# A change to a kernel

A Trainium2 kernel in raw Bass. Each change is traced through the code before it is run; then its result is given, and at the end why.

## The inputs

The reference program's inputs, by name, type and shape:

~~~text
L0_attn_hidden_states: float32 [4, 256, 512]
L0_attn_Wqkv: float32 [512, 544]
L0_attn_Wo: float32 [512, 512]
L0_ffn_router_w: float32 [512, 16]
L0_ffn_router_b: float32 [16]
L0_ffn_router_bias: float32 [16]
L0_ffn_ew1: float32 [16, 512, 128]
L0_ffn_eb1: float32 [16, 128]
L0_ffn_ew2: float32 [16, 512, 128]
L0_ffn_eb2: float32 [16, 128]
L0_ffn_ew3: float32 [16, 128, 512]
L0_ffn_eb3: float32 [16, 512]
L0_ffn_sw1: float32 [512, 256]
L0_ffn_sb1: float32 [256]
L0_ffn_sw2: float32 [512, 256]
L0_ffn_sb2: float32 [256]
L0_ffn_sw3: float32 [256, 512]
L0_ffn_sb3: float32 [512]
~~~

## The kernel

This version passes the check below. Parts that the changes do not touch are left out, as marked.

~~~python
from contextlib import ExitStack
import numpy as np
import concourse.bass as bass
from concourse import mybir
from concourse.alu_op_type import AluOpType as ALU
F32 = mybir.dt.float32
BF16 = mybir.dt.bfloat16
I32 = mybir.dt.int32
U32 = mybir.dt.uint32
ACT = mybir.ActivationFunctionType
AX_X = mybir.AxisListType.X
ds = bass.ds
P = 128
BATCH, SEQ, DIM = 4, 256, 512
TOKENS = BATCH * SEQ
NT = TOKENS // P
KC = DIM // P
E, GROUPS, INTER = 16, 4, 128
# ... lines 19 to 23 left out
EG = 4
# ... lines 25 to 27 left out
LAST = LEAD
# ... lines 29 to 32 left out
HEADS, HD = 32, 16
QT = SEQ // P
# ... lines 35 to 41 left out
R_REST = SPREAD * HD
# ... lines 43 to 58 left out
def shape_constants():
# ... lines 60 to 75 left out
    pos = np.arange(SEQ, dtype=np.float64)
    rows_q = np.concatenate([
        np.broadcast_to(bf16_parts(slopes)[:, :, None], (3, HEADS, SEQ)),
        bf16_parts(-slopes[:, None] * pos[None, :])])
    at = np.arange(SEQ)
    steps = [(t, n) for t in range(QT) for n in range(1, STEPS + 1)]
    step_q = np.stack([np.where((at // P == t) & (at % P // STEP < n), NEG, 0.0) for t, n in steps])
    step_k = np.stack([(at // P == t) & (at % P // STEP == n) for t, n in steps])
    rows_q = np.concatenate([rows_q, np.broadcast_to(step_q[:, None, :], (len(steps), HEADS, SEQ))]).astype(np.float32)
    rows_k = np.concatenate([np.tile(pos, (3, 1)), np.ones((3, SEQ)), step_k, np.ones((3, SEQ))])
    rows_k = np.repeat(rows_k[:, None, :], BATCH, 1).astype(np.float32)
    return {"const_f": const_f, "const_b": const_b, "rows_q": np.ascontiguousarray(rows_q), "rows_k": rows_k}
def build(nc, x_in, wqkv_in, wo_in, rw_in, rb_in, rbias_in, ew1, eb1, ew2, eb2, ew3, eb3,
          sw1, sb1, sw2, sb2, sw3, sb3, const_f, const_b, rows_q, rows_k, out):
    with ExitStack() as ctx:
        def sb(name, shape, dt=F32):
            return ctx.enter_context(nc.sbuf_tensor(name, shape, dt))
        sems = {}
        def sem(name):
            if name not in sems:
                sems[name] = ctx.enter_context(nc.semaphore(name))
            return sems[name]
        xn_dram = nc.dram_tensor("xn_dram", (TOKENS, DIM), F32).ap()
# ... lines 99 to 104 stand in the diff
        w3 = sb("w3", [P, E, DIM])
        turns = sb("turns", [P, KC * (DIM + 2 * HD)])
        sw12 = turns[:, 0:KC * 2 * SHARED].rearrange("p (c f) -> p c f", c=KC)
        wkv = turns[:, KC * 2 * SHARED:].rearrange("p (c f) -> p c f", c=KC)
        turns2 = sb("turns2", [P, KC * DIM])
        sw3s = turns2[:, 0:SHARED // P * DIM].rearrange("p (c d) -> p c d", d=DIM)
        wo = turns2[:].rearrange("p (c d) -> p c d", d=DIM)
        xg_first = turns2[:, SHARED // P * DIM:].rearrange("p (c d) -> p c d", d=DIM)
        rw = sb("rw", [P, KC, 2 * E])
        cf = sb("cf", [P, C_END])
        cb = sb("cb", [P, B_END], BF16)
        eb = sb("eb", [E, 2 * INTER])
        wj = sb("wj", [P, 2, KC, 2 * INTER])
        wq = wj[:].rearrange("p a c f -> p (a c f)").rearrange("p (c f) -> p c f", c=KC)
        shb = sb("shb", [P, 2, SHARED // P])
        e3x = sb("e3x", [GROWS, DIM], BF16)
        rbc = sb("rbc", [P, 2, E])
        neghalf = sb("neghalf", [P, NT])
        mark = sb("mark", [P, 1 + E // EG])
# ... lines 124 to 135 left out
        arena = sb("arena", [P, WORDS])
        used = {"ffn": 0, "att": 0}
        def view(kind, shape, dt=F32, at=None):
            n = int(np.prod(shape[1:]))
            words = n if dt != BF16 else (n + 1) // 2
            if at is None:
                at = used[kind]
                used[kind] += words
                assert used[kind] <= WORDS, (kind, used[kind])
            v = arena[0:shape[0], at:at + words]
            if dt != F32:
                v = v.bitcast(dt)
            if len(shape) == 2:
                return v
            names = "abcd"[:len(shape) - 1]
            return v.rearrange(f"p ({' '.join(names)}) -> p {' '.join(names)}",
                               **{c: s for c, s in zip(names, shape[1:])})
        xn = view("ffn", [P, NT, DIM])
        yg = view("ffn", [P, NT, CHOICES, DIM], at=0)
# ... lines 155 to 161 left out
        early = used["ffn"]
# ... lines 163 to 165 left out
        xg_at = used["ffn"]
        xg = view("ffn", [P, 2, DIM])
        xgT = view("ffn", [P, 2, KC, P])
        onehot_p = view("ffn", [P, CHOICES * NT, P], BF16, at=xg_at)
        onehot_j = view("ffn", [P, CHOICES * NT, 2, JP], BF16, at=xg_at + CHOICES * NT * P // 2)
        jcmp = view("ffn", [E, JP, E], at=xg_at + CHOICES * NT * P // 2 + CHOICES * NT * JP)
# ... lines 172 to 187 left out
        gate = view("ffn", [P, NT, E])
        grest = view("ffn", [P, NT, E])
        gparts = view("ffn", [P, NT, GROWS], BF16)
        cnt = view("ffn", [P, 4, E])
        cnti = view("ffn", [P, E], I32)
        slot = view("ffn", [P, CHOICES, NT])
        sloti = view("ffn", [P, CHOICES, NT], I32)
        sji = view("ffn", [P, 2, CHOICES * NT], I32)
        sjf = view("ffn", [P, 2, CHOICES * NT])
        listf = view("ffn", [P, JP])
        jexf = view("ffn", [E, JP])
        of_job = view("ffn", [E, JP])
        ebj = view("ffn", [P, 2, JP])
        jex = view("ffn", [1, JP], I32)
        jm = view("ffn", [1, 1], I32)
        later = view("ffn", [1, E // EG - 1])
# ... lines 204 to 209 stand in the diff
        nm = view("att", [P, QT, HEADS])
# ... lines 211 to 222 stand in the diff
        rb = view("att", [P, 2, SEQ], at=pr_at + KC * SEQ)
        qp = view("att", [P, 3, KC, SEQ], BF16, at=pr_at + 2 * 3 * 2 * P)
        def pr_blocks(par, pair):
            return pr[:, par, pair, :].rearrange("p (n h q) -> p n h q", n=3, h=2)
        ps = ctx.enter_context(nc.psum_tensor("ps", [P, 8, 512], F32))
        PS_GU, PS_HT, PS_Y, PS_XT, PS_MISC = 0, 2, 3, 5, 7
        ps_logit = ps[:, PS_MISC, 0:256].rearrange("p (c j e) -> p j c e", c=2, j=NT // 2)[:, :, :, 0:E]
        ps_rank = ps[:, PS_MISC, 256:384].rearrange("p (t e) -> p t e", e=E)
        ps_count = ps[:, PS_MISC, 384:384 + E]
        ps_list = ps[:, PS_MISC, 416:416 + 2 * JP]
        PS_ST, PS_S, PS_O, PS_A = 0, 4, 6, 7
        def z_bank(t):
            return PS_HT if t == 7 else PS_Y + t % 2
        def bc(ap, shape):
            return ap.to_broadcast(shape)
# ... lines 238 to 240 left out
        LN = ((range(0, NT // 2), range(NT // 2, NT)), tuple(range(QT * b, QT * (b + 1)) for b in range(BATCH)))
        ITEMS = (0, 1, None, 2, 3)
        K_RUNS = ((0, 3), (3, 2), (5, 1))
        FIRST_COUNTS = ((1, 2),) * 8 + ((2, 2),) * 2
        def first_heads(b, n):
            i = len(ITEMS) * (b - 2) + n
            at = sum(c for counts in FIRST_COUNTS[:i] for c in counts)
            half = at + FIRST_COUNTS[i][0]
            return range(at, half), range(half, half + FIRST_COUNTS[i][1])
# ... lines 250 to 253 left out
        def at_bank(b, t):
            return PS_S + 1 - t if b + 2 == BATCH else PS_O if b + 1 == BATCH and t == 1 else PS_A
        Q_INS = (16 * (len(QPART) + 1), 16 * len(QPART))
        def experts_in(eng, e, part):
            w = (ew1, ew2)[part]
            eng.dma_start(w12[:, e:e + EG, :, part * INTER:(part + 1) * INTER].rearrange("p e c f -> p (e c) f"),
                          w[e:e + EG].rearrange("e (c p) f -> p (e c) f", p=P)).then_inc(sem(f"ew_in{e // EG}"), 16)
        def k_rows(eng, b):
            eng.dma_start(kT[0:R_REST, b], k_dram[b].rearrange("d r t -> (d r) t")).then_inc(sem(f"q_in{b % 2}0"), 16)
        def ffn_sp(f):
            for t in range(NT):
                nc.sync.wait_ge(sem("xn"), NT * f + t + 1)
                nc.sync.dma_start(xn_dram[t * P:(t + 1) * P, :], xn[:, t, :]).then_inc(sem("xn_out"), 16)
            if f == 1:
                nc.sync.wait_ge(sem("a_wo"), NT)
# ... lines 269 to 277 stand in the diff
                    nc.sync.dma_start(w3[:, e:e + EG, :], ew3[e:e + EG].rearrange("e p d -> p e d")).then_inc(sem(f"ew_in{e // EG}"), 16)
            if f == 0:
                nc.sync.dma_start(wkv, wqkv_in[:, DIM:].rearrange("(c p) n -> p c n", p=P)).then_inc(sem("wqkv_in"), 16)
            nc.sync.wait_ge(sem("jex"), f + 1)
            rest = nc.sync.value_load(jm[:], min_val=JOBS_LEAST // 2 - AHEAD, max_val=JOBS // 2 - AHEAD)
            outs = nc.sync.to_reg(16 * rest + 32)
            nc.sync.wait_ge(sem(f"y_out{f}_1"), outs)
            nc.sync.wait_ge(sem(f"y_out{f}_0"), outs)
            nc.sync.wait_ge(sem("y_end"), 16 * (f + 1))
            def y_rows(tiles):
                for t in tiles:
                    nc.sync.dma_start(yg[:, t], y_dram.rearrange("(c n) d -> n c d", c=CHOICES)[t * P:(t + 1) * P]).then_inc(sem(f"yg{t}"), 16)
            y_rows(range(4))
            if f == 0:
                nc.sync.dma_start(wq, wqkv_in[:, 0:DIM].rearrange("(c p) n -> p c n", p=P)).then_inc(sem("wqkv_in"), 16)
# ... lines 293 to 298 left out
        def att_sp():
            sp = nc.sync
            def outs(b, items=range(len(ITEMS))):
                for n in items:
                    c = ITEMS[n]
                    sp.wait_ge(sem("parts"), len(ITEMS) * b + n + 1)
                    if c is None:
                        for at, count in K_RUNS:
                            sp.dma_start(k_dram[b, :, at:at + count], kp[:, 0:count]).then_inc(sem("k_out"), 16)
                    else:
                        sp.dma_start(q_dram[b, :, c * P:(c + 1) * P, :].rearrange("k p t -> p k t"), qp[:, :, c, :]).then_inc(sem(f"q_out{c}"), 16)
            def q_rows(b, first, last):
                p = b % 2
                for c in range(first // 8, last // 8):
                    sp.wait_ge(sem(f"q_out{c}"), 16 * (b + 1))
                if b >= 2:
                    sp.wait_ge(sem("st_done"), HEADS // 2 * (b - 2) + last // 2)
                for r in range(len(QPART)):
                    sp.dma_start(qside[r:R_REST:SPREAD, p, first:last],
                                 q_dram[b, QPART[r], first * HD:last * HD].rearrange("(h d) t -> d h t", d=HD)
                                 ).then_inc(sem(f"q_in{p}{0 if first == 0 else 1}"), 16)
                if first == 0:
                    sp.wait_ge(sem("k_out"), 16 * len(K_RUNS) * (b + 1))
                    k_rows(sp, b)
            def m_rows(b, half):
                p = b % 2
                heads = slice(half * HEADS // 2, (half + 1) * HEADS // 2)
                rows = [slice(q * HEADS + heads.start, q * HEADS + heads.stop) for q in range(QT)]
                sp.wait_ge(sem("m_parts"), 2 * b + half + 1)
                for q in range(QT):
                    sp.dma_start(m_dram[p, :, rows[q], :].rearrange("k r q -> r k q"), mp[rows[q]]).then_inc(sem("m_out"), 16)
                sp.wait_ge(sem("m_out"), 32 * (2 * b + half + 1))
                for q in range(QT):
                    sp.dma_start(qside[R_MAX:ROWS, p, heads, q * P:(q + 1) * P], m_dram[p, :, rows[q], :]).then_inc(sem(f"m_in{half}"), 16)
            outs(0, (0, 1, 2))
            sp.wait_ge(sem("comb"), NT // 2)
            q_rows(0, 0, HEADS // 2)
            outs(0, (3, 4))
            outs(1, (0, 1))
            q_rows(0, HEADS // 2, HEADS)
            outs(1, (2, 3, 4))
            sp.wait_ge(sem("comb"), NT)
            q_rows(1, 0, HEADS)
            outs(2)
            m_rows(0, 0)
# ... lines 344 to 359 stand in the diff
                odd_in(4 * b + 1)
                if b + 1 < BATCH:
                    m_rows(b + 1, 0)
                sums_of_even(4 * b + 2)
                odd_in(4 * b + 2)
                sums_of_even(4 * b + 3)
                if b + 2 < BATCH:
                    q_rows(b + 2, HEADS // 2, HEADS)
                odd_in(4 * b + 3)
                if b + 1 < BATCH:
                    m_rows(b + 1, 1)
        @block.sync
        def _(sp):
            for n in range(0, NT, 2):
                sp.dma_start(x[:, n:n + 2, :], x_in[n * P:(n + 2) * P, :].rearrange("(t p) d -> p t d", p=P)).then_inc(sem(f"x_in{n // 2}"), 16)
            sp.wait_ge(sem("pool_set"), 1)
            sp.dma_start(rw[:, :, 0:E], rw_in.rearrange("(c p) e -> p c e", p=P)).then_inc(sem("small_in"), 16)
            sp.dma_start(rbc[:, 0, :], rb_in.partition_broadcast(P)).then_inc(sem("small_in"), 16)
            sp.dma_start(rbc[:, 1, :], rbias_in.partition_broadcast(P)).then_inc(sem("small_in"), 16)
            sp.dma_start(shb[:, 0, :], sb1.rearrange("(c p) -> p c", p=P), allow_slow_non_contiguous=True).then_inc(sem("shb_in"), 16)
            sp.dma_start(shb[:, 1, :], sb2.rearrange("(c p) -> p c", p=P), allow_slow_non_contiguous=True).then_inc(sem("shb_in"), 16)
            for n in range(len(EPART)):
                sp.dma_start(e3f[n * E:(n + 1) * E, :], eb3).then_inc(sem("e3_in"), 16)
            sp.dma_start(e3f[len(EPART) * E:, :], sb3.partition_broadcast(len(EPART))).then_inc(sem("e3_in"), 16)
            sp.dma_start(eb[:, 0:INTER], eb1).then_inc(sem("bias_in"), 16)
            sp.dma_start(eb[:, INTER:], eb2).then_inc(sem("bias_in"), 16)
            experts_in(sp, 0, 1)
# ... lines 387 to 389 left out
            for t in range(NT):
                sp.wait_ge(sem("comb"), NT + t + 1)
                sp.dma_start(out[t * P:(t + 1) * P, :], x[:, t, :]).then_inc(sem("stored"), 16)
            sp.wait_ge(sem("stored"), 16 * NT)
        def bias_parts():
# ... lines 395 to 402 left out
            for n in range(2):
                link(pool.tensor_copy(e3x[:], e3f))
                link(pool.tensor_scalar(e3t, e3x[:], cf[0:GROWS, C_PART + n:C_PART + n + 1], None, ALU.mult))
# ... lines 406 to 423 left out
        def ln_rstd(f, n):
            nc.gpsimd.wait_ge(sem("var"), 2 * f + n + 1)
            at = slice(LN[f][n][0], LN[f][n][-1] + 1)
            nc.gpsimd.tensor_tensor(rstd[:, at], varE[:, at], neghalf[:, at], ALU.pow).then_inc(sem("rstd"), 1)
        def ffn_pool(f):
# ... lines 429 to 444 left out
            def scatter(rows, buf, done):
                pool.indirect_dma_start(y_dram, bass.IndirectOffsetOnAxis(ap=rows, axis=0), ysb[:, buf, :], None,
# ... lines 447 to 460 left out
            last = [pool.to_reg(2 * rest + k + 1) for k in range(LAST)]
            for k, done in enumerate(last):
                pool.wait_ge(sem("rowl"), f + 1)
                pool.wait_ge(sem(f"y_sb{f}"), done)
                par = k % 2
                if k == LAST - 1:
                    scatter(rowl[:, k:k + 1], 2, "y_end")
                else:
                    scatter(rowl[:, k:k + 1], par, f"y_out{f}_{par}")
# ... lines 470 to 472 left out
        def att_pool():
            pool = nc.gpsimd
            def parts(b, n):
                c, i = ITEMS[n], len(ITEMS) * b + n
                r, low = (rb[:, i % 2], qp[:, :, c, :]) if c is not None else (rb[0:HD, i % 2], kp)
# ... lines 478 to 515 left out
        def _(pool):
# ... lines 517 to 519 left out
            for g in range(1, E // EG):
# ... lines 521 to 527 left out
        def xnT_copy(f, t):
# ... lines 529 to 531 left out
            nc.scalar.copy(xnT[:, t].rearrange("p c q -> p (c q)"), ps[:, xn_bank(f, t), :]).then_inc(sem("xnT"), 1)
        def ffn_act(f):
# ... lines 534 to 547 left out
            act.copy(lgT[:], ps[:, PS_XT, 0:2 * P]).then_inc(sem("lgT"), 1)
            act.wait_ge(sem("lg"), f + 1)
            act.activation(t16[:].rearrange("p t e -> p (t e)"), lg[:].rearrange("p t e -> p (t e)"), ACT.Exp).then_inc(sem("rexp"), 1)
            def shared(first, last):
                for t in range(first, last):
                    if t == 4 + f:
                        for n in range(2):
                            act.wait_ge(sem("gt"), 2 * f + n + 1)
                            act.copy(gateT[:, 4 * n:4 * n + 4, :].rearrange("e t q -> e (t q)"), ps[0:GROWS, PS_XT + n, :]).then_inc(sem("gateT"), 1)
# ... lines 557 to 564 left out
            if f == 0:
                act.wait_ge(sem("need"), 1)
                counts = [act.value_load(need[0:1, g - 1:g], min_val=1, max_val=49) for g in range(1, E // EG)]
            shared(FIRST - 1, FIRST)
            if f == 0:
                act.wait_ge(sem("ew_in0"), 48)
                for g in range(1, E // EG):
                    act.wait_ge(sem(f"ew_in{g}"), counts[g - 1])
            def gather_copy(j, par):
                act.wait_ge(sem(f"xgt{f}"), j + 1)
                act.copy(xgT[:, par].rearrange("p c q -> p (c q)"), ps[:, PS_XT + par, :]).then_inc(sem(f"xgT{f}"), 1)
            def silu(j, par):
                act.wait_ge(sem(f"gu{f}"), j + 1)
                act.activation(sg[:, par, 0:INTER], ps[:, PS_GU + par, 0:P], ACT.Silu, bias=ebj[:, 0, ds(j, 1)]).then_inc(sem(f"silu{f}"), 1)
            def weights_copy(j, par, e):
                if not (type(j) is int and j < 2):
                    act.wait_ge(sem(f"gu{f}"), j - 1)
                act.copy(wj[:, par].rearrange("p c f -> p (c f)"), w12[:, ds(e, 1)].rearrange("p a c f -> p (a c f)")).then_inc(sem(f"wj{f}"), 1)
# ... lines 583 to 585 left out
            act.copy(ebj[:].rearrange("p n j -> p (n j)"), ps[:, PS_HT, 0:2 * JP]).then_inc(sem("ebj"), 1)
# ... lines 587 to 592 left out
            if f == 0:
                for g in range(1, E // EG):
# ... lines 595 to 607 left out
        def att_act():
            act = nc.scalar
            def xa_copy(b, tiles):
# ... lines 611 to 613 left out
                for t in tiles:
                    act.wait_ge(sem("a_xt"), QT * b + t + 1)
                    act.copy(xaT[b % 2][:, :, t * P:(t + 1) * P],
                             ps[:, xa_bank(b, t), :].rearrange("p (c q) -> p c q", c=KC)).then_inc(sem("a_xaT"), 1)
            def item(b, n):
                c = ITEMS[n]
                if c is None:
                    act.wait_ge(sem("a_k"), b + 1)
                    if b >= 1:
                        act.wait_ge(sem("k_out"), 16 * len(K_RUNS) * b)
                        act.wait_ge(sem("a_v"), b)
                    act.mul(kp[:, 0, :], ps[0:HD, PS_A, 0:SEQ], HD ** -0.5)
                    act.copy(kvT[:], ps[0:2 * HD, PS_A, 0:SEQ]).then_inc(sem("kvT"), 1)
                else:
                    act.wait_ge(sem("a_q"), KC * b + c + 1)
                    if b >= 1:
                        act.wait_ge(sem(f"q_out{c}"), 16 * b)
# ... lines 631 to 641 stand in the diff
                    act.copy(odd[:], ps[:, PS_O, 0:SEQ]).then_inc(sem("oT"), 1)
            def exps(n):
                if n == 0:
                    act.wait_ge(sem("a_q"), KC * BATCH)
                    act.wait_ge(sem("a_k"), BATCH)
                    act.wait_ge(sem("parts"), len(ITEMS) * BATCH)
                if n == 1:
                    for c in range(KC):
                        act.wait_ge(sem(f"q_out{c}"), 16 * BATCH)
                if n >= 2:
                    act.wait_ge(sem("pv"), n - 1)
                for pair in range(2):
                    act.wait_ge(sem("st_done"), 2 * n + pair + 1)
                    bank = PS_ST + 2 * pair
                    act.activation(pr[:, n % 2, pair, :], ps[:, bank:bank + 2, :].rearrange("p a b -> p (a b)")[:, 0:768], ACT.Exp).then_inc(sem("exp"), 1)
            xa_copy(0, (0, 1))
# ... lines 658 to 678 left out
        def _(act):
            act.dma_start(cf[:], const_f).then_inc(sem("cf_in"), 16)
            act.wait_ge(sem("pool_set"), 2)
            act.copy(mark[:, 0:1], neghalf[:, 0:1])
# ... lines 683 to 697 left out
        def ln_stats(f, n):
# ... lines 699 to 708 left out
            at = slice(tiles[0], tiles[-1] + 1)
            dve.tensor_scalar(varE[:, at], mv[:, at, 1], EPS, None, ALU.add).then_inc(sem("var"), 1)
        def ln_rows(f, t):
            dve = nc.vector
            dve.wait_ge(sem("rstd"), 2 * f + 1 + [t in tiles for tiles in LN[f]].index(True))
            dve.tensor_scalar(xn[:, t, :], x[:, t, :], mv[:, t, 0:1], rstd[:, t:t + 1],
                              ALU.subtract, ALU.mult).then_inc(sem("xn"), 1)
        def ffn_dve(f):
# ... lines 717 to 723 left out
            def shared_h(t):
# ... lines 725 to 729 left out
                dve.scalar_tensor_tensor(out=hidden[t // 2 % 2][:, t % 2, :], in0=ps[:, PS_GU + t % 2, SHARED:],
                                         scalar=shb[:, 1, t % 2:t % 2 + 1], in1=sg[:, t % 2, :],
                                         op0=ALU.add, op1=ALU.mult).then_inc(sem("s_h"), 1)
# ... lines 733 to 762 left out
            def scores():
                dve.wait_ge(sem("rexp"), f + 1)
                link(dve.tensor_reduce(red[:], t16[:], AX_X, ALU.add))
                link(dve.reciprocal(red[:], red[:]))
                link(dve.tensor_tensor(t16[:], t16[:], bc(red[:, :, None], [P, NT, E]), ALU.mult))
                link(dve.tensor_tensor(sc[:], t16[:], bc(rbc[:, 1:2, :], [P, NT, E]), ALU.add))
            def groups(between):
# ... lines 770 to 783 left out
                link(dve.tensor_scalar(keep[:], keep[:], -NEG, NEG, ALU.mult, ALU.add))
# ... lines 785 to 787 left out
            def experts():
# ... lines 789 to 795 left out
                dve.tensor_scalar(hv[:], etop[:, :, 0:CHOICES], 0.5, None, ALU.mult)
# ... lines 797 to 800 left out
            def gates():
                dve.tensor_tensor(t16[:], oh[:, 1], bc(etop[:, :, 1:2], [P, NT, E]), ALU.mult)
                link(dve.tensor_tensor(lg[:], oh[:, 0], bc(etop[:, :, 0:1], [P, NT, E]), ALU.mult))
                dve.tensor_tensor(gate[:], lg[:], t16[:], ALU.add).then_inc(sem("gate"), 1)
            def weights_needed():
                link(dve.tensor_tensor(later[:], iota[0:1, EG:E:EG], bc(jexf[0:1, 2:3], [1, E // EG - 1]), ALU.is_le))
                dve.tensor_scalar(need[:], later[:], 48.0, 1.0, ALU.mult, ALU.add).then_inc(sem("need"), 1)
            def slots(between):
# ... lines 809 to 829 left out
                link(dve.tensor_scalar(cnt[:, 3, :], cnt[:, 3, :], float(P), None, ALU.mult))
                link(dve.tensor_tensor(t16[:], ps_rank, bc(cnt[:, 3:4, :], [P, NT, E]), ALU.add))
                for c in range(CHOICES):
                    ins = dve.tensor_tensor(oh[:, c], oh[:, c], t16[:], ALU.mult)
# ... lines 834 to 844 left out
                link(dve.tensor_scalar(onehot_j[:, :, 0, :], onehot_j[:, :, 1, :], cf[:, C_PIDX:C_PIDX + 1], None, ALU.mult))
                dve.tensor_tensor(onehot_j[:, :, 1, :], onehot_j[:, :, 1, :], bc(cf[:, C_ROW:C_ROW + n, None], [P, n, JP]),
                                  ALU.mult).then_inc(sem("onehot"), 1)
# ... lines 848 to 854 left out
            def shared_x(t):
                dve.wait_ge(sem("s_z"), NT * f + t + 1)
                dve.scalar_tensor_tensor(out=x[:, t, :], in0=ps[:, z_bank(t), :], scalar=0.5, in1=x[:, t, :],
                                         op0=ALU.mult, op1=ALU.add).then_inc(sem("s_x"), 1)
            def pairs_x(t):
# ... lines 860 to 864 left out
                link(dve.scalar_tensor_tensor(out=x[:, t, :], in0=yg[:, t, 0, :], scalar=hv[:, t, 0:1], in1=x[:, t, :],
                                              op0=ALU.mult, op1=ALU.add))
                dve.scalar_tensor_tensor(out=x[:, t, :], in0=yg[:, t, 1, :], scalar=hv[:, t, 1:2], in1=x[:, t, :],
                                         op0=ALU.mult, op1=ALU.add).then_inc(sem("comb"), 1)
            def biases_x(t):
                dve.wait_ge(sem("c"), BIASED * f + t + 1)
                dve.wait_ge(sem("s_x"), NT * f + t + 1)
                dve.scalar_tensor_tensor(out=x[:, t, :], in0=ps[:, PS_XT + t % 2, :], scalar=0.5, in1=x[:, t, :],
                                         op0=ALU.mult, op1=ALU.add).then_inc(sem("biased"), 1)
# ... lines 874 to 900 left out
            def gated(j, par):
                dve.wait_ge(sem(f"silu{f}"), j + 1)
                dve.scalar_tensor_tensor(out=hj[:, par, :], in0=ps[:, PS_GU + par, P:2 * P], scalar=ebj[:, 1, ds(j, 1)], in1=sg[:, par, 0:P],
                                         op0=ALU.add, op1=ALU.mult).then_inc(sem(f"h{f}"), 1)
            def rows_out(j, par, first=False):
                dve.wait_ge(sem(f"y{f}"), j + 1)
                if not first:
                    dve.wait_ge(sem(f"y_out{f}_{par}"), first_stores(j, par))
                dve.tensor_copy(ysb[:, par, :], ps[:, PS_Y + par, :]).then_inc(sem(f"y_sb{f}"), 1)
            def last_rows_out(j, par):
                dve.wait_ge(sem(f"y{f}"), j + 1)
                dve.tensor_copy(ysb[:, 2, :], ps[:, PS_Y + par, :]).then_inc(sem(f"y_sb{f}"), 1)
            def first_stores(j, par):
                return 8 * (j - par)
# ... lines 915 to 960 left out
        def att_norm(b):
# ... lines 962 to 965 left out
            for q in range(QT):
                t = QT * b + q
                dve.tensor_scalar(xa[b % 2][:, q, :], x[:, t, :], mv[:, t, 0:1], rstd[:, t:t + 1],
                                  ALU.subtract, ALU.mult).then_inc(sem("a_xn"), 1)
        def att_dve(pairs_x, shared_h, shared_x):
            dve = nc.vector
            link = link_a
            def rest(b, n):
# ... lines 974 to 976 left out
                if c is None:
                    dve.wait_ge(sem("kvT"), b + 1)
                    dve.scalar_tensor_tensor(out=rb[0:HD, i % 2], in0=kvT[0:HD, :], scalar=HD ** -0.5, in1=kp[:, 0, :],
                                             op0=ALU.mult, op1=ALU.subtract).then_inc(sem("rest"), 1)
                else:
                    dve.wait_ge(sem("q1"), KC * b + c + 1)
                    dve.tensor_tensor(rb[:, i % 2], ps[:, PS_ST + c, 0:SEQ], qp[:, 0, c, :], ALU.subtract).then_inc(sem("rest"), 1)
            def values(b):
                dve.wait_ge(sem("a_v"), b + 1)
                dve.tensor_copy(vv[:, b, :, 1:2 * HD:2], ps[:, PS_A, SEQ:SEQ + QT * 2 * HD].rearrange("p (t d) -> p t d", t=QT)[:, :, HD:]).then_inc(sem("v_in"), 1)
            def maxima(b, h, bank):
                dve.wait_ge(sem("s_done"), HEADS * b + h + 1)
                dve.tensor_reduce(m3[:, h:h + 1, :], ps[:, bank, 0:3 * P].rearrange("p (n k) -> p n k", n=3),
                                  AX_X, ALU.max).then_inc(sem("s_max"), 1)
            def maxima_signed(b, half):
                hs = slice(half * HEADS // 2, (half + 1) * HEADS // 2)
                dve.wait_ge(sem("s_max"), HEADS * b + hs.stop)
                link(dve.tensor_tensor(m3[:, hs, 1], m3[:, hs, 1], m3[:, hs, 2], ALU.max))
                dve.tensor_scalar(nm[:, 0, hs], m3[:, hs, 0], -1.0, None, ALU.mult)
                dve.tensor_scalar(nm[:, 1, hs], m3[:, hs, 1], -1.0, None, ALU.mult).then_inc(sem("m_nm"), 1)
            def maxima_parts(b, half):
                n = 2 * b + half
                dve.wait_ge(sem("m_t"), n + 1)
                if n >= 1:
                    dve.wait_ge(sem("m_out"), 32 * n)
                src = ps[0:QT * HEADS, m_bank(b, half), 0:P]
                link(dve.tensor_copy(mp[:, 0, :], src))
# ... lines 1004 to 1015 stand in the diff
                dve.tensor_tensor(x[:, at, :], ps[:, at_bank(b, t), :], x[:, at, :], ALU.add).then_inc(sem("att_x"), 1)
            def row_stats(t):
                dve.wait_ge(sem("att_x"), t + 1)
                dve.bn_stats(st[:, t, :], x[:, t, :]).then_inc(sem("stats"), 1)
            pairs_x(0)
            pairs_x(1)
            att_stats(0)
            shared_h(7)
            att_norm(0)
            shared_x(6)
            pairs_x(2)
            shared_x(7)
            pairs_x(3)
            att_stats(1)
            dve.memset(nm[:], 0.0)
# ... lines 1031 to 1061 left out
                    for h in late_heads[1:]:
                        maxima(0, h, PS_S + 1 + h % 2)
                    if n == 3:
                        values(b)
                    if (b, n) == (3, 0):
                        maxima_signed(0, 0)
            maxima_signed(0, 1)
            maxima_parts(0, 1)
            for b in range(BATCH):
                more = b + 1 < BATCH
                for q in range(HEADS // 4):
                    n = 8 * b + q
                    if q == 0 and b >= 1:
                        maxima_signed(b, 1)
                    if q == 4 and more:
                        maxima_signed(b + 1, 0)
# ... lines 1078 to 1086 stand in the diff
                    if more:
                        maxima(b + 1, 4 * q + 2, PS_S)
                        maxima(b + 1, 4 * q + 3, PS_S + 1)
                    if q == 0 and b >= 1:
# ... lines 1091 to 1113 stand in the diff
                row_stats(QT * (BATCH - 1) + t)
        @block.vector
        def _(dve):
            att_dve(*ffn_dve(0))
            ffn_dve(1)
        def xn_turn(f, t):
            pe = nc.tensor
            pe.wait_ge(sem("xn"), NT * f + t + 1)
            if t >= 2:
                pe.wait_ge(sem("xnT"), NT * f + t - 1)
            for c in range(KC):
                ins = pe.transpose(ps[:, xn_bank(f, t), c * P:(c + 1) * P], xn[:, t, c * P:(c + 1) * P], ident)
            ins.then_inc(sem("xt"), 1)
        def shared_up(f, t, parts=(0, 1)):
            pe = nc.tensor
            pair, half = t // 2, t % 2
            if t >= 2:
                pe.wait_ge(sem("s_h"), NT * f + t - 1)
            for part in parts:
                cols = slice(part * SHARED + half * P, part * SHARED + half * P + P)
# ... lines 1134 to 1138 left out
        def ffn_pe(f):
# ... lines 1140 to 1235 left out
            def turn(j, par, n):
                first = type(j) is int and j in (2, 3)
                pe.wait_ge(sem(f"xg{f}_{j if first else par}"), n)
                rows = xg_first if first else xg
                for c in range(KC):
                    ins = pe.transpose(ps[:, PS_XT + par, c * P:(c + 1) * P], rows[:, par, c * P:(c + 1) * P], ident)
# ... lines 1242 to 1244 left out
            def up(j, par, before=None):
# ... lines 1246 to 1249 left out
                for n in range(2):
                    o = ps[:, PS_GU + par, n * P:(n + 1) * P]
                    for c in range(KC):
                        ins = pe.matmul(o, wj[:, par, c, n * INTER:(n + 1) * INTER], xgT[:, par, c, :], start=(c == 0), stop=(c == KC - 1))
                ins.then_inc(sem(f"gu{f}"), 1)
            def down(j, par, e, before=None):
# ... lines 1256 to 1258 left out
                pe.matmul(ps[:, PS_Y + par, :], hj[:, par, :], w3[:, ds(e, 1), :], start=True, stop=True).then_inc(sem(f"y{f}"), 1)
# ... lines 1260 to 1294 left out
        def att_pe(shared_down):
# ... lines 1296 to 1304 left out
            def q_product(b, c, chunks=range(KC)):
# ... lines 1306 to 1311 left out
                for k in chunks:
                    ins = pe.matmul(ps[:, PS_ST + c, 0:SEQ], wq[:, k, c * P:(c + 1) * P], xaT[b % 2][:, k, :], start=(k == 0), stop=(k == KC - 1))
                if KC - 1 in chunks:
                    ins.then_inc(sem("a_q"), 1)
            def kv_product(b, chunks=range(KC)):
                if 0 in chunks and b >= 1:
                    pe.wait_ge(sem("v_in"), b)
                for k in chunks:
                    ins = pe.matmul(ps[0:2 * HD, PS_A, 0:SEQ], wkv[:, k, :], xaT[b % 2][:, k, :], start=(k == 0), stop=(k == KC - 1))
                if KC - 1 in chunks:
                    ins.then_inc(sem("a_k"), 1)
            def v_turn(b):
                pe.wait_ge(sem("kvT"), b + 1)
                for q in range(QT):
                    ins = pe.transpose(ps[:, PS_A, SEQ + q * 2 * HD:SEQ + (q + 1) * 2 * HD], kvT[:, q * P:(q + 1) * P], cf[0:2 * HD, C_ID:C_ID + 2 * HD])
# ... lines 1327 to 1350 left out
                          qside[0:ROWS, p, 2 * g:2 * g + 2, :].rearrange("r h (t q) -> r h t q", t=QT), start=True, stop=True)
                pe.matmul(ps[:, bank + 1, 0:2 * P], kT[0:ROWS, b, P:2 * P], qside[0:ROWS, p, 2 * g:2 * g + 2, P:2 * P],
                          start=True, stop=True).then_inc(sem("st_done"), 1)
            def weigh(n):
                b = n // 8
                pe.wait_ge(sem("sel"), 2 * n + 2)
                if n >= 1:
                    pe.wait_ge(sem("oT"), n)
                for k in range(QT):
                    for h in range(4):
                        o = ps[32 * h:32 * h + 32, PS_O, k * P:SEQ].rearrange("p (t q) -> p t q", q=P)
                        ins = pe.matmul(o, vv[:, b, k, 1 - n % 2:1 - n % 2 + 2 * HD], pr_blocks(n % 2, h // 2)[:, k * QT:(k + 1) * QT - k, h % 2, :],
                                        start=(k == 0), stop=True, skip_group_check=True)
                ins.then_inc(sem("pv"), 1)
            def max_turn(b, half):
# ... lines 1366 to 1372 stand in the diff
            def first_scores(heads):
                for h in heads:
                    if h == 0:
                        pe.wait_ge(sem("a_xaT"), QT * 2)
                        pe.wait_ge(sem("rows_in"), 32)
                    scores(0, h, PS_S + 1 + h % 2)
            for t in range(QT):
                xa_turn(0, t)
            shared_down(NT - 1)
            pe.wait_ge(sem("wqkv_in"), 32)
            for b in range(BATCH):
                for n, c in enumerate(ITEMS):
                    product = (lambda chunks: kv_product(b, chunks)) if c is None else (lambda chunks: q_product(b, c, chunks))
                    if b < 2:
                        product(range(KC))
# ... lines 1388 to 1403 left out
            pe.wait_ge(sem("v_in"), BATCH)
            max_turn(0, 1)
            pe.wait_ge(sem("rest"), len(ITEMS) * BATCH)
            for b in range(BATCH):
                more = b + 1 < BATCH
                for q in range(HEADS // 4):
                    n = 8 * b + q
                    if (b, q) == (0, 0):
                        pe.wait_ge(sem("rows1_in"), 16)
                    if (b, q) == (1, 1):
                        pe.wait_ge(sem("wo_in"), 32)
                    if (b, q) == (0, 0):
                        pe.wait_ge(sem("m_parts"), 1)
                    if more:
                        scores(b + 1, 4 * q, PS_S)
# ... lines 1419 to 1424 stand in the diff
                    if more:
                        scores(b + 1, 4 * q + 3, PS_S + 1)
                    if n == 1:
                        pe.wait_ge(sem("s_max"), HEADS)
                    if n >= 1:
                        weigh(n - 1)
                    if q == 0 and b >= 1:
                        if b >= 2:
                            pe.wait_ge(sem("att_x"), QT * (b - 1))
                        max_turn(b, 1)
# ... lines 1435 to 1463 stand in the diff
            weigh(last)
# ... lines 1465 to 1470 stand in the diff
                out_part(BATCH - 1, t, KC - 2)
            xn_turn(1, 4)
            xn_turn(1, 5)
            for t in range(QT):
                out_part(BATCH - 1, t, KC - 1)
            pe.wait_ge(sem("exp"), 2 * 8 * BATCH)
            shared_up(1, 0)
            shared_up(1, 1, (0,))
        @block.tensor
        def _(pe):
            pe.wait_ge(sem("cf_in"), 16)
            att_pe(ffn_pe(0))
            ffn_pe(1)(NT - 1)
_INS = ['L0_attn_hidden_states', 'L0_attn_Wqkv', 'L0_attn_Wo', 'L0_ffn_router_w', 'L0_ffn_router_b', 'L0_ffn_router_bias',
        'L0_ffn_ew1', 'L0_ffn_eb1', 'L0_ffn_ew2', 'L0_ffn_eb2', 'L0_ffn_ew3', 'L0_ffn_eb3',
        'L0_ffn_sw1', 'L0_ffn_sb1', 'L0_ffn_sw2', 'L0_ffn_sb2', 'L0_ffn_sw3', 'L0_ffn_sb3']
def kernel(**inputs):
# ... lines 1488 to 1495 left out
    for name, a in named.items():
# ... lines 1497 to 1499 left out
        args.append(nc.dram_tensor(f"in_{name}_dram", a.shape, _mybir.dt.from_np(a.dtype), kind="ExternalInput").ap())
    args.append(nc.dram_tensor("out_0_dram", (TOKENS, DIM), _mybir.dt.float32, kind="ExternalOutput").ap())
    build(nc, *args)
    r = _run(nc, [arrays], core_ids=[0])
    return r.results[0]["out_0_dram"].reshape(BATCH, SEQ, DIM)
~~~

## The check

Each version is built for the chip and then run in the instruction-level simulator with its race detector on. The run must end, and the outputs must be finite and agree with the reference within bounds. A version can fail by a data race, a semaphore race, a deadlock, NaN or inf, wrong values, a read of memory that it has not written, or a refusal by the build. The simulator fills memory that was never written with NaN and refuses most reads of bytes that still belong to an earlier tile.

## Change 1, to the kernel above

~~~diff
--- before.py
+++ after.py
@@ -99,6 +99,7 @@
         y_dram = nc.dram_tensor("y_dram", (ROWS_Y, DIM), F32).ap()
         q_dram = nc.dram_tensor("q_dram", (BATCH, 3, DIM, SEQ), BF16).ap()
         k_dram = nc.dram_tensor("k_dram", (BATCH, HD, len(KPART), SEQ), BF16).ap()
+        r_dram = nc.dram_tensor("r_dram", (P, SEQ), F32).ap()
         m_dram = nc.dram_tensor("m_dram", (2, 3, QT * HEADS, P), BF16).ap()
         x = sb("x", [P, NT, DIM])
         w12 = sb("w12", [P, E, KC, 2 * INTER])
@@ -204,6 +205,7 @@
         need = view("ffn", [1, E // EG - 1], I32)
         qside = view("att", [P, 2, HEADS, SEQ], BF16)
         kT = view("att", [P, BATCH, SEQ], BF16)
+        kp_at = used["att"]
         kp = view("att", [HD, 3, SEQ], BF16)
         odd = view("att", [P, SEQ])
         m3 = view("att", [P, HEADS, 3])
@@ -211,12 +213,13 @@
         mr = view("att", [QT * HEADS, P])
         mp = view("att", [QT * HEADS, 3, P], BF16)
         vv = view("att", [P, BATCH, QT, 2 * HD + 2])
+        sums = (view("att", [P, SEQ], at=kp_at), view("att", [P, SEQ], at=used["att"]))
         kvT = view("att", [2 * HD, SEQ])
         used["att"] = max(used["att"], early)
         aT = [view("att", [P, KC, SEQ]) for _ in range(2)]
         xa = [a.rearrange("p c t -> p (c t)").rearrange("p (t d) -> p t d", t=QT) for a in aT[::-1]]
         xaT0 = view("att", [P, KC, SEQ])
-        even, sums = xaT0[:, 0:2], xaT0[:, 2:4]
+        inverse = xaT0
         pr_at = used["att"]
         pr = view("att", [P, 2, 2, 3 * 2 * P])
         xaT = (xaT0, view("att", [P, KC, SEQ], at=pr_at))
@@ -269,9 +272,6 @@
                 nc.sync.dma_start(sw3s, sw3.rearrange("(c p) d -> p c d", p=P)).then_inc(sem("wo_in"), 16)
             if f == 0:
                 for e in range(0, E, EG):
-                    if e + EG == E:
-                        for j in range(4):
-                            nc.sync.wait_ge(sem(f"xg0_{j}"), 16)
                     for part in range(2):
                         if e > 0:
                             experts_in(nc.sync, e, part)
@@ -344,16 +344,36 @@
             outs(3)
             m_rows(0, 1)
             def sums_of_even(p):
+                b, c = p // KC, p % KC
+                last = b + 1 == BATCH
                 sp.wait_ge(sem("oT"), 2 * p + 1)
-                sp.dma_start(sums[0::2, p % 2], even[1::2, p % 2]).then_inc(sem(f"even_sums{p % 2}"), 16)
+                if last and c >= 2:
+                    sp.wait_ge(sem("normed"), b + c - 1)
+                into, rows = (sums[(c + 1) % 2], slice(0, P, 2)) if last else (sums[b % 2], slice(2 * c, P, 32) if c else slice(0, P, 2))
+                sp.dma_start(into[rows], aT[b % 2][rows.start + 1::rows.step, c]).then_inc(sem(f"even_sums{p % 2}"), 16)
             def odd_in(p):
+                b, c = p // KC, p % KC
+                last = b + 1 == BATCH
                 sp.wait_ge(sem("oT"), 2 * p + 2)
-                sp.dma_start(sums[1::2, p % 2], odd[0::2]).then_inc(sem(f"odd_in{p % 2}"), 16)
+                into, rows = (sums[(c + 1) % 2], slice(0, P, 2)) if last else (sums[b % 2], slice(2 * c, P, 32) if c else slice(0, P, 2))
+                sp.dma_start(into[rows.start + 1::rows.step], odd[rows]).then_inc(sem(f"odd_in{p % 2}"), 16)
                 sp.wait_ge(sem(f"even_sums{p % 2}"), 16 * (p // 2 + 1))
-                sp.dma_start(even[1::2, p % 2], odd[1::2]).then_inc(sem(f"odd_in{p % 2}"), 16)
+                sp.dma_start(aT[b % 2][1::2, c], odd[1::2]).then_inc(sem(f"odd_in{p % 2}"), 16)
+            def inverses(b):
+                sp.wait_ge(sem("a_rec"), b + 1)
+                if b >= 1:
+                    sp.wait_ge(sem("normed"), b)
+                sp.dma_start(r_dram, sums[b % 2]).then_inc(sem("r_out"), 16)
+                sp.wait_ge(sem("r_out"), 16 * (b + 1))
+                for h in range(4):
+                    for g in range(2):
+                        at = 32 * h + g
+                        sp.dma_start(inverse[at:32 * h + 32:2], r_dram[at:at + 2 * KC:2].partition_broadcast(HD)).then_inc(sem("r_in"), 16)
             for b in range(BATCH):
                 sums_of_even(4 * b)
                 odd_in(4 * b)
+                if b >= 1:
+                    inverses(b - 1)
                 sums_of_even(4 * b + 1)
                 if b + 2 < BATCH:
                     q_rows(b + 2, 0, HEADS // 2)
@@ -631,11 +651,12 @@
                     act.copy(qp[:, 0, c, :], ps[:, PS_ST + c, 0:SEQ]).then_inc(sem("q1"), 1)
             def outputs(n):
                 p = n // 2
+                b, c = p // KC, p % KC
                 act.wait_ge(sem("pv"), n + 1)
                 if n % 2 == 0:
-                    if p >= 2:
-                        act.wait_ge(sem("normed"), p - 1)
-                    act.copy(even[:, p % 2], ps[:, PS_O, 0:SEQ]).then_inc(sem("oT"), 1)
+                    if b >= 2 and c == 0:
+                        act.wait_ge(sem("a_wo"), QT * (b - 1))
+                    act.copy(aT[b % 2][:, c, :], ps[:, PS_O, 0:SEQ]).then_inc(sem("oT"), 1)
                 else:
                     if p >= 1:
                         act.wait_ge(sem(f"odd_in{(p - 1) % 2}"), 32 * ((p - 1) // 2 + 1))
@@ -1004,12 +1025,22 @@
                 link(dve.tensor_tensor(mr[:], src, mp[:, 0, :], ALU.subtract))
                 link(dve.tensor_copy(mp[:, 1, :], mr[:]))
                 dve.tensor_tensor(mp[:, 2, :], mr[:], mp[:, 1, :], ALU.subtract).then_inc(sem("m_parts"), 1)
-            def normalise(p):
+            def invert(b):
+                for par in range(2):
+                    dve.wait_ge(sem(f"even_sums{par}"), 32 * (b + 1))
+                    dve.wait_ge(sem(f"odd_in{par}"), 64 * (b + 1))
+                dve.reciprocal(sums[b % 2], sums[b % 2]).then_inc(sem("a_rec"), 1)
+            def normalise(b):
+                dve.wait_ge(sem("r_in"), 16 * 8 * (b + 1))
+                dve.tensor_tensor(aT[b % 2], aT[b % 2], inverse, ALU.mult).then_inc(sem("normed"), 1)
+            def normalise_last(c):
+                p, b = KC * (BATCH - 1) + c, BATCH - 1
                 dve.wait_ge(sem(f"even_sums{p % 2}"), 16 * (p // 2 + 1))
                 dve.wait_ge(sem(f"odd_in{p % 2}"), 32 * (p // 2 + 1))
-                dve.reciprocal(sums[:, p % 2], sums[:, p % 2]).then_inc(sem("a_rec"), 1)
-                dve.wait_ge(sem("a_rec"), p + 1)
-                dve.tensor_tensor(aT[p // KC % 2][:, p % KC, :], even[:, p % 2], sums[:, p % 2], ALU.mult).then_inc(sem("normed"), 1)
+                s = sums[(c + 1) % 2]
+                dve.reciprocal(s, s).then_inc(sem("a_rec"), 1)
+                dve.wait_ge(sem("a_rec"), b + c + 1)
+                dve.tensor_tensor(aT[b % 2][:, c, :], aT[b % 2][:, c, :], s, ALU.mult).then_inc(sem("normed"), 1)
             def residual(b, t):
                 dve.wait_ge(sem("a_wo"), QT * b + t + 1)
                 at = QT * b + t
@@ -1078,9 +1109,13 @@
                     if more:
                         maxima(b + 1, 4 * q, PS_S)
                         maxima(b + 1, 4 * q + 1, PS_S + 1)
-                    if n >= 4 and n % 2 == 0:
-                        normalise(n // 2 - 2)
-                    if q == 4 and b >= 1:
+                    if q == 2 and b >= 1:
+                        invert(b - 1)
+                    if q == 4 and not more:
+                        normalise(b - 1)
+                    if q in (4, 6) and not more:
+                        normalise_last(q // 2 - 2)
+                    if q == 6 and b >= 1:
                         residual(b - 1, 0)
                     if q == 0 and b >= 2:
                         residual(b - 2, 1)
@@ -1091,23 +1126,25 @@
                         maxima_parts(b, 1)
                     if q == 4 and more:
                         maxima_parts(b + 1, 0)
-                    if q in (1, 2) and b >= 2:
-                        row_stats(QT * (b - 2) + q - 1)
-                    if q == 2 and b >= 2:
+                    if q == 4 and b >= 1 and more:
+                        normalise(b - 1)
+                    if q == 7 and b >= 1:
+                        row_stats(QT * (b - 1))
+                    if q == 1 and b >= 2:
+                        row_stats(QT * (b - 2) + 1)
                         ln_stats(1, b - 2)
                     if b + 1 == BATCH and q in (3, 4, 5, 6):
                         if q == 3:
                             dve.wait_ge(sem("st_done"), HEADS // 2 * b)
                         ln_rows(1, q - 3)
-                    if b + 1 == BATCH and q == 6:
+                    if b + 1 == BATCH and q == 7:
                         residual(b - 1, 1)
-                        for t in range(QT * (b - 1), QT * b):
-                            row_stats(t)
+                        row_stats(QT * (b - 1) + 1)
                         ln_stats(1, b - 1)
-            normalise(4 * BATCH - 2)
+            normalise_last(KC - 2)
             ln_rows(1, 4)
             ln_rows(1, 5)
-            normalise(4 * BATCH - 1)
+            normalise_last(KC - 1)
             for t in range(QT):
                 residual(BATCH - 1, t)
             for t in range(QT):
@@ -1366,7 +1403,7 @@
                 pe.wait_ge(sem("m_nm"), 2 * b + half + 1)
                 pe.transpose(ps[0:QT * HEADS, m_bank(b, half), 0:P], nm[:].rearrange("p t h -> p (t h)"), ident).then_inc(sem("m_t"), 1)
             def out_part(b, t, c):
-                pe.wait_ge(sem("normed"), KC * b + c + 1)
+                pe.wait_ge(sem("normed"), b + 1 if b + 1 < BATCH else b + c + 1)
                 ins = pe.matmul(ps[:, at_bank(b, t), :], aT[b % 2][:, c, t * P:(t + 1) * P], wo[:, c, :], start=(c == 0), stop=(c == KC - 1))
                 if c == KC - 1:
                     ins.then_inc(sem("a_wo"), 1)
@@ -1419,6 +1456,10 @@
                     scores_t(b, 2 * q)
                     if more:
                         scores(b + 1, 4 * q + 1, PS_S + 1)
+                    if q == 5 and b >= 1 and more:
+                        pe.wait_ge(sem("m_parts"), 2 * b + 3)
+                        out_part(b - 1, 0, 0)
+                        out_part(b - 1, 0, 1)
                     if more:
                         scores(b + 1, 4 * q + 2, PS_S)
                     scores_t(b, 2 * q + 1)
@@ -1435,29 +1476,25 @@
                     if q == 4 and more:
                         if b == 0:
                             pe.wait_ge(sem("m_parts"), 2)
-                        else:
-                            pe.wait_ge(sem("att_x"), QT * (b - 1) + 1)
                         max_turn(b + 1, 0)
                     if b >= 1 and more:
-                        if q in (1, 5):
-                            pe.wait_ge(sem("m_parts"), 2 * b + 2 + q // 4)
-                        for c in ((), (0,), (1, 2), (3,))[q % 4]:
-                            out_part(b - 1, q // 4, c)
+                        if q == 5:
+                            out_part(b - 1, 0, 2)
+                            out_part(b - 1, 0, 3)
+                        if q == 6:
+                            pe.wait_ge(sem("att_x"), QT * (b - 1) + 1)
+                        if q >= 6:
+                            out_part(b - 1, 1, 2 * q - 12)
+                            out_part(b - 1, 1, 2 * q - 11)
                     if not more:
-                        if q == 0:
+                        if q == 5:
                             pe.wait_ge(sem("s_max"), HEADS * BATCH)
-                        if q < 4:
-                            out_part(b - 1, 0, q)
-                        if q == 4:
-                            out_part(b - 1, 1, 0)
-                            out_part(b - 1, 1, 1)
-                        if q == 5:
-                            out_part(b - 1, 1, 2)
-                            out_part(b - 1, 1, 3)
-                        if q == 6:
+                        if q in (5, 6):
+                            for c in range(KC):
+                                out_part(b - 1, q - 5, c)
+                        if q == 7:
                             pe.wait_ge(sem("m_parts"), 2 * b + 2)
-                        if q >= 6:
-                            out_part(b, 0, q - 6)
+                            out_part(b, 0, 0)
             last = 8 * BATCH - 1
             pe.wait_ge(sem("att_x"), QT * (BATCH - 1))
             xn_turn(1, 0)
@@ -1465,6 +1502,7 @@
             for t in range(1, 4):
                 xn_turn(1, t)
             pe.wait_ge(sem("oT"), last + 1)
+            out_part(BATCH - 1, 0, 1)
             for c in range(KC - 2):
                 out_part(BATCH - 1, 1, c)
             for t in range(QT):
~~~

### Trace

1. The diff, hunk by hunk.
 - `r_dram` (P, SEQ) F32 is added in DRAM.
 - `kp_at` records the arena word where `kp` starts.
 - `sums` becomes two [P, SEQ] views, at `kp_at` and on `kvT`. `inverse` is all of `xaT0`, and `even` goes away.
 - `ffn_sp` loses four `xg0_j` waits.
 - `sums_of_even` and `odd_in` write `sums`, `aT` and the `even_sums`/`odd_in` semaphores by new row slices. `inverses` is new, with `r_out` and `r_in`.
 - `outputs` on ScalarE copies `PS_O` straight into `aT`, waiting on `a_wo`.
 - `invert`, `normalise` and `normalise_last` replace `normalise` on VectorE, with `a_rec` and `normed` recounted.
 - The DVE schedule moves residuals and row stats.
 - `out_part` waits on the new `normed` values, and the PE schedule moves `out_part` and one `max_turn` wait.

2. Do the sums reach the right rows? In `weigh`, even n puts values on even rows and sums on odd rows; odd n is the reverse. For c=0 the slice is (0,128,2), so `into` is filled on every row by the two DMAs. For c=2 the slice is (4,128,32): rows 4, 36, 68, 100 from `aT` rows 5, 37, 69, 101, and rows 5, 37, ... from `odd[4::32]`. So row 32h+2c+g holds head (h, g) of chunk c. `inverses` reads `r_dram[at:at+8:2]`, with at=32h+g, as 4 rows broadcast to 16 partitions `inverse[at:32h+32:2]`, giving [16, 4, 256]. The values agree, last trip at=97 included.

3. Are c=0 and c=1 writes to one row of `sums` ordered? `odd_in(p)` waits for `even_sums` of its p. Its first DMA is finished before `odd_in(p+1)` because `oT` = 2p+4 comes from the odd copy, which waits `odd_in{(p-1) % 2}` at 32 per use. Closed.

4. Counts. `even_sums` rises 32 and `odd_in` 64 per parity and batch, as `invert` waits. `r_in` rises 8·16 = 128, as `normalise` waits. `a_rec` is 3 after three inverts, and `normalise_last(0)` waits for 3+0+1 = 4. `normed` is 3, then 4 to 7; `out_part(3, t, c)` waits 4+c. SP at p=14 waits 4 before reusing `sums[1]`, and at p=15 waits 5 before reusing `sums[0]`. These fit.

5. Can `inverse` or `r_dram` be overwritten early? `inverses(b)` waits `normed` >= b, which follows `r_in` of the previous batch, so both former uses are over. `xaT0`'s product reads ended before `a_q` reached 16, which `exps(0)` awaits. `aT` as `xa` closes the same way. For b=2, `act.wait_ge(sem("a_wo"), QT * (b - 1))` covers the readers of batch 0.

6. Does the schedule cycle? At b=1, `invert(0)` sits at n=10 and needs `oT` 8, from earlier weighs. SP, after `odd_in(4)`, waits for `a_rec` 1; ScalarE is held only later, at output n=13, which needs `odd_in` of p=5. `normalise(0)` at q=4 precedes PE's q=5 products, and `m_parts` 5 comes from the same DVE turn. Residual(0,0) at DVE q=6 needs q=5 products, and PE waits for `att_x` 1 after its q=6 scores. At b=3, products of batch 2 run at q=5 and 6 and residuals at DVE q=6 and 7. No cycle shows.

7. PSUM: the removed `att_x` wait before `max_turn(b+1, 0)`. Batch b-1 has no product yet at q=4, batch b-2 was awaited at q=0 for b=2, and `m_nm` follows the earlier `maxima_parts` reads on VectorE. The lines of `m_bank` are left out; nothing printed collides. The removed `xg0_j` waits preceded loads into `w12` and `w3`, separate tensors from `xg` and `xg_first`; they read as pacing.

8. Overlay of `sums[1]` on `kvT`: both are 256 words. First write is at p=4, after `oT` 9, after PE's `weigh`, which follows every `v_turn`; the DVE reads ended before `parts` 20. Closed.

9. Overlay of `sums[0]` on `kp`. `kp` is [16, 3, 256] BF16, 384 words; `sums[0]` takes its first 256 on all partitions. Who still reads `kp`? In `outs(3)`, for the None item, SP issues three DMAs `sp.dma_start(k_dram[b, :, at:at + count], kp[:, 0:count]).then_inc(sem("k_out"), 16)`, bringing `k_out` to 192. Who waits for 192 before the first write, in `sums_of_even(0)`, rows 0, 2, ..., 126?

10. Candidates. ScalarE's `item` for b=3 waits 16·3·3 = 144. `q_rows(0)` and `q_rows(1)` wait 48 and 96. `q_rows(2, 0, 16)` waits 144 and runs after `sums_of_even(1)`. `q_rows(3, 0, 16)` waits 192, but runs in trip b=1, after `sums_of_even(5)`. `exps(0)` waits `a_q`, `a_k` and `parts`; `parts` says Pool has written `kp`, not that the DMA has read it. `exps(1)` waits `q_out` at 64 for `qp`, with nothing on `k_out`. `m_rows` waits cover `m_out` only.

11. Does SP's own queue order the two? The Trainium skill's DMA page says completion is not FIFO per issuing engine and nothing orders DMAs across the 16 engines; the full completion count is the ordering an author has. The two transfers also split differently: 16 partitions of `kp` against 64 rows of `sums`. So the read of `kp` on partitions 0, 2, ..., 14 and the write of `sums[0]` there are unordered. Some ScalarE, Pool and DVE lines are left out; no printed line waits for `k_out` 192 earlier.

12. Weighing: row mapping, counts and schedule hold. The one open place is `sums[0]` over `kp` at p=0, in every schedule without a covering wait. In time the DMA would likely have finished long before, so the values would be right, yet the detector should report a read and a write that no semaphore orders. The forecast is a data race, with some doubt for the unprinted lines.

Verdict before the run: it fails with a data race (chance of passing: 30 in 100).

### Result

The version passed the check.

## Why change 1 passed

A near version failed with a data race:

~~~text
RaceCondition: Single-core race (core 0)
WRITE(arena) without proper synchronization with prior op READ(arena) which is PE instruction #1324, but this WRITE is only synchronized with PE instructions through #1287.
Prior Instruction I-5303 :  PE Matmult wait:S[normed]>=3 out=[dt.float32@ps_set+2560:[[4096, 128], [1, 512]]] in=[dt.float32@turns2_set:[[2048, 128], [1, 512]], dt.float32@arena_set+10496:[[16912, 128], [1, 128]]] start_tensor_calc=True stop_tensor_calc=False tile_size=(128, 128) tile_position=(0, 0) 
[cut]
~~~

From that version to this one:

~~~diff
--- before.py
+++ after.py
@@ -349,5 +349,5 @@
                 sp.wait_ge(sem("oT"), 2 * p + 1)
                 if last and c >= 2:
-                    sp.wait_ge(sem("normed"), p - KC)
+                    sp.wait_ge(sem("normed"), b + c - 1)
                 into, rows = (sums[(c + 1) % 2], slice(0, P, 2)) if last else (sums[b % 2], slice(2 * c, P, 32) if c else slice(0, P, 2))
                 sp.dma_start(into[rows], aT[b % 2][rows.start + 1::rows.step, c]).then_inc(sem(f"even_sums{p % 2}"), 16)
@@ -1112,4 +1112,6 @@
                     if q == 2 and b >= 1:
                         invert(b - 1)
+                    if q == 4 and not more:
+                        normalise(b - 1)
                     if q in (4, 6) and not more:
                         normalise_last(q // 2 - 2)
@@ -1125,5 +1127,5 @@
                     if q == 4 and more:
                         maxima_parts(b + 1, 0)
-                    if q == 4 and b >= 1:
+                    if q == 4 and b >= 1 and more:
                         normalise(b - 1)
                     if q == 7 and b >= 1:
~~~

The easiest break is in trip b=3, q=4, where one count, `normed`, is raised by two functions. `out_part(2, t, c)` waits for `b + 1` = 3, which must mean that `normalise(2)` has written `aT[0]`.

VectorE's code places `normalise(b - 1)` under `if q == 4 and not more:` directly before `normalise_last(q // 2 - 2)`. The third increment is therefore batch 2's product, and the last batch takes counts 4 to 7.

In the near version `normalise(b - 1)` came only later in the same trip, under `if q == 4 and b >= 1:`. `normalise_last(0)` then made the third increment. The message names the reader: a matmul with `wait:S[normed]>=3`, `start_tensor_calc=True`, output at 2560 = 5·512. That is bank 5, `PS_S + 1 - t` with t=0, so the reader is `out_part(2, 0, 0)` on `aT[0]`. The write is not named; it is likely `normalise(2)`, which rewrites all of `aT[0]` with nothing ordering it after that read.

The first hunk mends a separate fault that the message does not report. `p - KC` is 10 at p=14 and 11 at p=15, while `normed` ends at 7, so SP's wait there could never be met; `b + c - 1` gives 4 and 5.

The rule comes from the code and the message: a threshold proves a write of the raising engine only if that write makes that increment or comes before it in the raising engine's order.

On a chip. No chip run of this version is shown, and a pass in the simulator leaves that open.

The trace in hindsight. Steps 10 and 11 went wrong, and with them the forecast of step 12; the facts of step 9 are right. Step 10 dismissed the decisive line with "`m_rows` waits cover `m_out` only". `m_rows(0, 1)` runs after `outs(3)` and before `sums_of_even(0)`, and there SP waits for `m_out` 64.

Step 11 cited the DMA page's non-FIFO remark, whose case is a later transfer on fewer engines. The same page says each engine's increment lands only after every earlier write from that engine, across queues. The `kp` transfers have 16 outermost rows on both sides, as have the `mp` ones, so the page's rule gives k=16 to each. `m_out` at 64 then implies that the `kp` stores have landed and so that `kp` has been read. Step 11 compared `kp` with the `sums` transfer instead of with this wait. Which rule the simulator applied is not shown.

Step 4 stated "`normed` is 3, then 4 to 7" correctly, but did not quote the order of `normalise` and `normalise_last` at q=4, which decides it.

To carry over. When a change lets two functions raise one semaphore, check in the issuing engine's order which call makes each awaited count. Before calling two DMAs unordered, check whether a full-count wait on an intervening DMA of the same queue over the same engines already covers the first.
